# A change to a kernel

A Trainium2 kernel in raw Bass. Each change is traced through the code before it is run; then its result is given, and at the end why.

## The inputs

From the reference program:

~~~python
kernel_name = 'mk_seq_preln_d1_jaxref_r8_41d28f'
_drawn_inputs = setup_inputs
def setup_inputs(seed: int=0):
    np.random.seed(seed)
    _w = jnp.asarray
    def _L0_attn_setup():
        import jax, jax.numpy as jnp
        import numpy as np
        EMBED_DIM = 128
        NUM_HEADS = 8
        NUM_POINTS = 4
        B, N = (4, 1024)
        key = jax.random.key(seed)
        ks = jax.random.split(key, 8)
        C, H, P = (EMBED_DIM, NUM_HEADS, NUM_POINTS)
        sc = 1.0 / np.sqrt(C)
        x = jax.random.normal(ks[0], (B, N, C), dtype=jnp.float32)
        W_off = jax.random.normal(ks[1], (C, H * P * 2), dtype=jnp.float32) * sc
        b_off = jax.random.normal(ks[2], (H * P * 2,), dtype=jnp.float32) * 0.1
        W_attn = jax.random.normal(ks[3], (C, H * P), dtype=jnp.float32) * sc
        b_attn = jax.random.normal(ks[4], (H * P,), dtype=jnp.float32) * 0.1
        W_out = jax.random.normal(ks[5], (C, C), dtype=jnp.float32) * sc
        b_out = jax.random.normal(ks[6], (C,), dtype=jnp.float32) * 0.1
        return {'x': x, 'W_off': W_off, 'b_off': b_off, 'W_attn': W_attn, 'b_attn': b_attn, 'W_out': W_out, 'b_out': b_out}
    _L0_attn_in = _L0_attn_setup()
    def _L0_ffn_setup():
        import jax, jax.numpy as jnp
        import numpy as np
        B, S, D, M, E, K = (2, 256, 128, 176, 8, 2)
        key = jax.random.key(seed)
        k0, k1, k2, k3, k4 = jax.random.split(key, 5)
        scale = 0.02
        return {'x': jax.random.normal(k0, (B, S, D), dtype=jnp.float32), 'w_gate': jax.random.normal(k1, (D, E), dtype=jnp.float32) * scale, 'w_g': jax.random.normal(k2, (E, D, M), dtype=jnp.float32) * scale, 'w_u': jax.random.normal(k3, (E, D, M), dtype=jnp.float32) * scale, 'w_d': jax.random.normal(k4, (E, M, D), dtype=jnp.float32) * scale}
    _L0_ffn_in = _L0_ffn_setup()
    _d = {'L0_attn_x': _L0_attn_in['x'], 'L0_attn_W_off': _L0_attn_in['W_off'], 'L0_attn_b_off': _L0_attn_in['b_off'], 'L0_attn_W_attn': _L0_attn_in['W_attn'], 'L0_attn_b_attn': _L0_attn_in['b_attn'], 'L0_attn_W_out': _L0_attn_in['W_out'], 'L0_attn_b_out': _L0_attn_in['b_out'], 'L0_ffn_w_gate': _L0_ffn_in['w_gate'], 'L0_ffn_w_g': _L0_ffn_in['w_g'], 'L0_ffn_w_u': _L0_ffn_in['w_u'], 'L0_ffn_w_d': _L0_ffn_in['w_d']}
    _x0 = _d['L0_attn_x']
    _d['L0_attn_x'] = jax.random.normal(jax.random.fold_in(jax.random.key(seed), 1), (4, 512, 128), dtype=_x0.dtype)
    del _x0
    return _d
def setup_inputs(seed=0):
    import zlib
    import numpy as np
    out = dict(_drawn_inputs(seed))
    spreads = {}
    factors = {'L0_attn_b_attn': 4.986,
     'L0_attn_b_out': 5.002,
     'L0_ffn_w_gate': 8.0,
     'L0_ffn_w_g': 8.0,
     'L0_ffn_w_u': 8.0,
     'L0_ffn_w_d': 8.0}
    for name, (base, spread) in spreads.items():
        noise = np.random.default_rng([zlib.crc32(name.encode()), seed]).standard_normal(out[name].shape)
        drawn = base * np.exp(spread * noise) if base else spread * noise
        out[name] = jnp.asarray(drawn.astype(out[name].dtype))
    for name, factor in factors.items():
        out[name] = (out[name] * factor).astype(out[name].dtype)
    return out
~~~

## The kernel

This version passes the check below. Parts that the changes do not touch are left out, as marked.

~~~python
import concourse.bass as bass
from concourse import mybir
from contextlib import ExitStack
def deform_attn_then_moe(nc, x, w_off, b_off, w_attn, b_attn, w_out, b_out, w_gate, w_g, w_u, w_d, out):
    fp32, fp32r, bf16, i32 = (mybir.dt.float32, mybir.dt.float32r, mybir.dt.bfloat16, mybir.dt.int32)
    ALU = mybir.AluOpType
    ACT = mybir.ActivationFunctionType
    AX = mybir.AxisListType
    B, N, C = x.shape
    P = 128
    T = N // P
    NE, _, FM = w_g.shape
    HALL = NE * FM
    M = HALL // P
    HP = w_attn.shape[1]
    NP = 4
    NHD = HP // NP
    LO, HI = 16, C // 16
    JL = P // LO
    QL = HP // JL
    PIECES = 3
    GK = 2 * NE
    EPS = 1e-5
    LOWEST = -3.0e38
    LAG = 3
    NH = 3
    NS = 4
# ... lines 28 to 31 left out
    with ctx:
        def sb(name, shape, dt=fp32):
            return ctx.enter_context(nc.sbuf_tensor(name, shape, dt))
        def sem(name):
            return ctx.enter_context(nc.semaphore(name))
# ... lines 37 to 46 left out
        wgt = sb("wgt", [P, NE])
        wgt2 = sb("wgt2", [P, 2, NE], fp32r)
# ... lines 49 to 56 left out
        col = sb("col", [P, 4])
        row_n = sb("row_n", [P, HP], i32)
        seat = sb("seat", [HP, QL * JL, LO], bf16)
# ... lines 60 to 65 left out
        spread = sb("spread", [GK, HALL], fp32r)
# ... lines 67 to 94 left out
        loT = sb("loT", [HP, N], bf16)
        rep = sb("rep", [P, QL, N], bf16)
# ... lines 97 to 107 left out
        xlo = sb("xlo", [P, 2, N], fp32r)
        sc = sb("sc", [P, T, NE])
        top = sb("top", [P, T, 8])
        tkey = sb("tkey", [P, T, 8])
        kgt = sb("kgt", [P, T, NE])
        keq = sb("keq", [P, T, NE])
        key = sb("key", [P, T, NE])
        one1 = sb("one1", [P, T, NE])
        both = sb("both", [P, T, NE])
        sign = sb("sign", [P, T, NE])
        gap = sb("gap", [P, T])
        th = sb("th", [P, T])
        gs = sb("gs", [P, T, NE])
        g2 = sb("g2", [P, T, 2, NE], fp32r)
        gT = sb("gT", [GK, 2, N], fp32r)
        sg = sb("sg", [P, 2, N])
        su = sb("su", [P, 2, N])
        hh = sb("hh", [P, NH, N])
        hhi = sb("hhi", [P, NS, N], fp32r)
        hlo = sb("hlo", [P, NS, N], fp32r)
        gw = sb("gw", [P, 2, N])
        ys = sb("ys", [P, N])
        def bank(name):
            return ctx.enter_context(nc.psum_tensor(name, [P, 512], fp32))
        ps_g = [bank("ps_g0"), bank("ps_g1")]
        ps_u = [bank("ps_u0"), bank("ps_u1")]
        ps_w, ps_y = bank("ps_w"), bank("ps_y")
        ps_s = [bank("ps_s0"), bank("ps_s1")]
        ld_x = [sem(f"ld_x{b}") for b in range(B)]
        ld_p, ld_wo, ld_bo, ld_wgt = map(sem, ["ld_p", "ld_wo", "ld_bo", "ld_wgt"])
        ld_w = [sem(f"ld_w{i}") for i in range(3)]
        st_out = sem("st_out")
        pool_c, ident_ok, identb_ok, sel_ok, seat_ok, spread_ok, wcat_ok, whi_ok, wlo_ok, cwp_ok, cw_ok, wgt_ok = map(
            sem, ["pool_c", "ident_ok", "identb_ok", "sel_ok", "seat_ok", "spread_ok", "wcat_ok", "whi_ok", "wlo_ok",
                  "cwp_ok", "cw_ok", "wgt_ok"])
        dve, pool = sem("dve"), sem("pool")
        (var_ok, rs_ok, nb_ok, pr_ok, sub_ok, exp_ok, tv_ok, tp_ok, tr_ok, tbd_ok, lo_ok, wt_ok) = map(sem, [
            "var_ok", "rs_ok", "nb_ok", "pr_ok", "sub_ok", "exp_ok", "tv_ok", "tp_ok", "tr_ok", "tbd_ok", "lo_ok", "wt_ok"])
        (hi_ok, xn_ok, xnp_ok, xnT_ok, prp_ok, xb_ok, eqh_ok, aw_ok, oh_ok, look_ok, ss_ok) = map(sem, [
            "hi_ok", "xn_ok", "xnp_ok", "xnT_ok", "prp_ok", "xb_ok", "eqh_ok", "aw_ok", "oh_ok", "look_ok", "ss_ok"])
        lop_ok, loT_ok = sem("lop_ok"), sem("loT_ok")
        repp_ok, rep_ok = sem("repp_ok"), sem("rep_ok")
        (varb_ok, rsb_ok, xn2_ok, xn2p_ok, xhi_ok, xlo_ok, scp_ok, sc_ok, gap_ok, th_ok, g2_ok, gTp_ok,
         gT_ok, y_ok, yp_ok, out_ok) = map(sem, [
             "varb_ok", "rsb_ok", "xn2_ok", "xn2p_ok", "xhi_ok", "xlo_ok", "scp_ok", "sc_ok", "gap_ok",
             "th_ok", "g2_ok", "gTp_ok", "gT_ok", "y_ok", "yp_ok", "out_ok"])
        (pg_ok, pu_ok, pw_ok, gw_ok, sg_ok, su_ok, hh_ok, hhi_ok, hlo_ok, dn_ok) = map(sem, [
            "pg_ok", "pu_ok", "pw_ok", "gw_ok", "sg_ok", "su_ok", "hh_ok", "hhi_ok", "hlo_ok", "dn_ok"])
        TURNS = [(0, 1), (1, 2), (2, B)]
        PR_AT = {0: (ps_u[0], 0), 1: (ps_u[1], 0), 2: (ps_y, 0), 3: (ps_y, 256)}
        def turn(b):
            return next(i for i, (b0, b1) in enumerate(TURNS) if b < b1)
        def tiles(b0, b1):
            return slice(b0 * T, b1 * T)
        block = ctx.enter_context(nc.Block())
        @block.sync
        def _(sp):
            xv = x.rearrange("b (t p) c -> b p t c", p=P)
            sp.dma_start(xs[:, 0:T, :], xv[0]).then_inc(ld_x[0], 16)
            sp.dma_start(wp[:, 0:2 * HP], w_off).then_inc(ld_p, 16)
            sp.dma_start(wp[:, 2 * HP:3 * HP], w_attn).then_inc(ld_p, 16)
            for b in range(1, B):
                sp.dma_start(xs[:, b * T:(b + 1) * T, :], xv[b]).then_inc(ld_x[b], 16)
            sp.dma_start(raw[:, 0, :].rearrange("p (e m) -> p e m", e=NE), w_g_v).then_inc(ld_w[0], 16)
            sp.dma_start(raw[:, 1, :].rearrange("p (e m) -> p e m", e=NE), w_u_v).then_inc(ld_w[1], 16)
            sp.dma_start(raw[:, 2, :].rearrange("p (c d) -> p c d", c=M), w_d_v).then_inc(ld_w[2], 16)
            ov = out.rearrange("b (t p) c -> b p t c", p=P)
# ... lines 175 to 179 left out
        def _(eng):
# ... lines 181 to 188 left out
            eng.iota(part[:, :], pattern=[[0, 1]], base=0, channel_multiplier=1).then_inc(pool_c, 1)
            eng.iota(row_n[:, :], pattern=[[1, HP]], base=0, channel_multiplier=0).then_inc(pool_c, 1)
            eng.iota(row_hi_i[:, :, :], pattern=[[1, HI], [0, JL]], base=0, channel_multiplier=0).then_inc(pool_c, 1)
            eng.iota(rank_i[:, :], pattern=[[-1, NE]], base=NE, channel_multiplier=0).then_inc(pool_c, 1)
            eng.memset(ones[:, :], 1.0).then_inc(pool_c, 1)
            link(eng.memset(mhalf[:, :], -0.5))
# ... lines 195 to 209 left out
            def weigh_hi(b):
                eng.wait_ge(eqh_ok, b + 1)
                eng.wait_ge(wt_ok, turn(b) + 1)
                if b >= 1:
                    eng.wait_ge(ss_ok, b)
                eng.tensor_tensor(aw[:, :, :, :], eqh[:, :, :, :],
                                  wt[:, tiles(b, b + 1), :].rearrange("p t (q j) -> p (t q) j", j=JL)
                                  .unsqueeze(2).to_broadcast([P, T * QL, HI, JL]), ALU.mult).then_inc(aw_ok, 1)
            rstd(ve, mv, rs, tiles(0, 1), var_ok, 1, rs_ok)
            residual(0)
# ... lines 220 to 245 left out
        def _(act):
            act.dma_start(bp[:, 0:2 * HP], b_off.partition_broadcast(P)).then_inc(ld_p, 16)
            act.dma_start(bp[:, 2 * HP:3 * HP], b_attn.partition_broadcast(P)).then_inc(ld_p, 16)
            act.dma_start(bo[:, :], b_out.partition_broadcast(P)).then_inc(ld_bo, 16)
            act.dma_start(wgt[:, :], w_gate).then_inc(ld_wgt, 16)
            act.dma_start(wo[:, :], w_out).then_inc(ld_wo, 16)
            A = nc.scalar.activation
            def channels(b):
                act.wait_ge(xnp_ok, b + 1)
                A(xnT[:, b, :], ps_g[b % 2][:, :], ACT.Copy).then_inc(xnT_ok, 1)
            def norm1(b):
                act.wait_ge(nb_ok, 1)
                act.wait_ge(xnp_ok, b - 1)
                for t in range(b * T, (b + 1) * T):
                    A(xn[:, t % (2 * T), :], xs[:, t, :], ACT.Identity, bias=nb[:, t:t + 1], scale=rs[:, t:t + 1]
                      ).then_inc(xn_ok, 1)
            def exps(i):
                t = tiles(*TURNS[i])
                act.wait_ge(sub_ok, i + 1)
                A(ex[:, t, :, :], ex[:, t, :, :], ACT.Exp).then_inc(exp_ok, 1)
            def weights_hi(i):
                act.wait_ge(ld_w[i], 16)
                A(whi[:, i, :], raw[:, i, :], ACT.Copy).then_inc(whi_ok, 1)
            def low_T(b):
                act.wait_ge(lop_ok, b + 1)
                if b >= 1:
                    act.wait_ge(repp_ok, QL * b)
                A(loT[:, :], ps_s[1][0:HP, 0:256].bitcast(bf16), ACT.Copy).then_inc(loT_ok, 1)
            def digits(b, q0, q1):
                for q in range(q0, q1):
                    act.wait_ge(repp_ok, b * QL + q + 1)
                    if b >= 1 and q == 0:
                        act.wait_ge(oh_ok, b)
                    A(rep[:, q, :], ps_s[q % 2][:, :], ACT.Copy).then_inc(rep_ok, 1)
            def x_hi(b):
                act.wait_ge(xn2p_ok, b + 1)
                if b >= 2:
                    act.wait_ge(pu_ok, M * (b - 1))
                A(xhi[:, b % 2, :], ps_s[0][:, :], ACT.Copy).then_inc(xhi_ok, 1)
            def split(b):
                act.wait_ge(gap_ok, b + 1)
                A(th[:, :], gap[:, :], ACT.Tanh, scale=0.5).then_inc(th_ok, 1)
            def gates_T(b):
                act.wait_ge(gTp_ok, b + 1)
                if b >= 2:
                    act.wait_ge(pw_ok, M * (b - 1))
                A(gT[:, b % 2, :], ps_s[1][0:GK, :], ACT.Copy).then_inc(gT_ok, 1)
            channels(0)
            weights_hi(0)
            channels(1)
            exps(0)
            low_T(0)
            digits(0, 0, QL)
            weights_hi(1)
            norm1(2)
            exps(1)
            low_T(1)
            channels(2)
            norm1(3)
            digits(1, 0, QL)
            channels(3)
            x_hi(0)
            weights_hi(2)
            exps(2)
            act.wait_ge(ident_ok, 1)
            A(warm[:, :], ident[:, 0:1], ACT.Silu)
            split(0)
            def high(j):
                act.wait_ge(hh_ok, j + 1)
                if j >= NS:
                    act.wait_ge(dn_ok, j - NS + 1)
                A(hhi[:, j % NS, :], hh[:, j % NH, :], ACT.Copy).then_inc(hhi_ok, 1)
            def y_out(b):
                act.wait_ge(dn_ok, M * (b + 1))
                if b >= 1:
                    act.wait_ge(yp_ok, b)
                A(ys[:, :], ps_y[:, :], ACT.Copy).then_inc(y_ok, 1)
            def gate(j):
                act.wait_ge(pw_ok, j + 1)
                if j >= 2:
                    act.wait_ge(hh_ok, j - 1)
                A(gw[:, j % 2, :], ps_w[:, :], ACT.Copy).then_inc(gw_ok, 1)
            for b in range(B):
                for m in range(M):
                    k = b * M + m
                    act.wait_ge(pg_ok, k + 1)
                    if k >= 2:
                        act.wait_ge(su_ok, k - 1)
                    A(sg[:, k % 2, :], ps_g[k % 2][:, :], ACT.Silu).then_inc(sg_ok, 1)
                    if k == 1:
                        gates_T(0)
                        gate(0)
                    if k >= 1:
                        gate(k)
                        high(k - 1)
                    if m == 2 and b >= 1:
                        y_out(b - 1)
                    if b + 1 < B:
                        if m == 6:
                            x_hi(b + 1)
                        if m == 8:
                            split(b + 1)
# ... lines 348 to 359 left out
        def _(eng):
            n = [0]
            V = nc.vector
            def did(ins):
                n[0] += 1
                ins.then_inc(dve, 1)
                return n[0]
            def after(step):
                eng.wait_ge(dve, step)
            def link(ins):
                after(did(ins))
# ... lines 371 to 383 left out
            def neg_bias(t):
                eng.wait_ge(rs_ok, 3)
                V.scalar_tensor_tensor(out=nb[:, t], in0=mv[:, t, 0], scalar=-1.0, in1=rs[:, t],
                                       op0=ALU.mult, op1=ALU.mult).then_inc(nb_ok, 1)
            def norm1(b):
                eng.wait_ge(rs_ok, turn(b) + 1)
                if b >= 2:
                    eng.wait_ge(xnp_ok, b - 1)
                normalise(xn, xs, mv, rs, b, xn_ok)
            def norm2(b):
                eng.wait_ge(rsb_ok, b + 1)
                if b >= 1:
                    eng.wait_ge(xn2p_ok, b)
                normalise(xn2, x2, mvb, rsb, b, xn2_ok)
            def project(i):
                b0, b1 = TURNS[i]
                eng.wait_ge(prp_ok, b1)
                u, o = PR_AT[b0]
                nt = (b1 - b0) * T
                V.tensor_tensor(pr[:, tiles(b0, b1), :],
                                u[:, o:o + nt * 2 * HP].rearrange("p (t n) -> p t n", t=nt),
                                bcat[:, :].unsqueeze(1).to_broadcast([P, nt, 2 * HP]), ALU.add).then_inc(pr_ok, 1)
                eng.wait_ge(pr_ok, i + 1)
            step = {}
            def clamp(i):
                t = tiles(*TURNS[i])
                step["cc"] = did(V.tensor_scalar(cc[:, t, :], pr[:, t, 0:HP], C - 1.0, -float(C), ALU.min, ALU.max))
            def magnitude(i):
                t = tiles(*TURNS[i])
                after(step["cc"])
                step["ia"] = did(V.scalar_tensor_tensor(out=ia[:, t, :], in0=cc[:, t, :], scalar=-1.0,
                                                        in1=cc[:, t, :], op0=ALU.mult, op1=ALU.max))
            def to_int(i):
                t = tiles(*TURNS[i])
                after(step["ia"])
                step["ii"] = did(V.tensor_copy(ii[:, t, :], ia[:, t, :]))
                step["ng"] = did(V.tensor_scalar(ng[:, t, :], cc[:, t, :], -1.0, -float(C), ALU.is_le, ALU.mult))
            def rounded_up(i):
                t = tiles(*TURNS[i])
                after(step["ii"])
                step["ig"] = did(V.tensor_tensor(ig[:, t, :], ii[:, t, :], ia[:, t, :], ALU.is_gt))
            def wrap_by(i):
                t = tiles(*TURNS[i])
                after(step["ng"])
                step["fl"] = did(V.tensor_tensor(fl[:, t, :], ii[:, t, :], ng[:, t, :], ALU.add))
            def wrap(i):
                t = tiles(*TURNS[i])
                after(step["fl"])
                step["cc"] = did(V.tensor_tensor(cc[:, t, :], fl[:, t, :], ig[:, t, :], ALU.subtract))
            def index(i):
                t = tiles(*TURNS[i])
                after(step["cc"])
                step["ix"] = did(V.scalar_tensor_tensor(out=ix[:, t, :], in0=cc[:, t, :], scalar=-1.0,
                                                        in1=cc[:, t, :], op0=ALU.mult, op1=ALU.max))
            def high_digit(i):
                t = tiles(*TURNS[i])
                after(step["ix"])
                step["ih"] = did(V.tensor_scalar(ih[:, t, :], ix[:, t, :], 4, None, ALU.arith_shift_right))
            def both_digits(i):
                t = tiles(*TURNS[i])
                after(step["ih"])
                V.scalar_tensor_tensor(out=lo[:, t, :], in0=ih[:, t, :], scalar=-float(LO), in1=ix[:, t, :],
                                       op0=ALU.mult, op1=ALU.add).then_inc(lo_ok, 1)
                V.tensor_copy(hi[:, t, :], ih[:, t, :]).then_inc(hi_ok, 1)
            def logits(t):
                return pr[:, t, HP:2 * HP].rearrange("p t (h q) -> p t h q", q=NP)
            def points_max(i):
                t = tiles(*TURNS[i])
                step["mx"] = did(V.tensor_reduce(mx[:, t, :], logits(t), AX.X, ALU.max))
            def points_sub(i):
                t = tiles(*TURNS[i])
                after(step["mx"])
                nt = t.stop - t.start
                V.tensor_tensor(ex[:, t, :, :], logits(t), mx[:, t, :].unsqueeze(3).to_broadcast([P, nt, NHD, NP]),
                                ALU.subtract).then_inc(sub_ok, 1)
            def points_sum(i):
                t = tiles(*TURNS[i])
                eng.wait_ge(exp_ok, i + 1)
                step["sm"] = did(V.tensor_reduce(sm[:, t, :], ex[:, t, :, :], AX.X, ALU.add))
            def points_inv(i):
                t = tiles(*TURNS[i])
                after(step["sm"])
                step["sm"] = did(V.reciprocal(sm[:, t, :], sm[:, t, :]))
            def points_out(i):
                t = tiles(*TURNS[i])
                after(step["sm"])
                nt = t.stop - t.start
                V.tensor_tensor(wt[:, t, :].rearrange("p t (h q) -> p t h q", q=NP), ex[:, t, :, :],
                                sm[:, t, :].unsqueeze(3).to_broadcast([P, nt, NHD, NP]), ALU.mult
                                ).then_inc(wt_ok, 1)
            def table_in(i):
                b0, b1 = TURNS[i]
                eng.wait_ge(xnT_ok, b1)
                V.tensor_tensor(tv[:, b0:b1, :], own[:, :].unsqueeze(1).to_broadcast([P, b1 - b0, HI]),
                                xnT[:, b0:b1, 0:1].to_broadcast([P, b1 - b0, HI]), ALU.mult).then_inc(tv_ok, 1)
            def table_got(i):
                b0, b1 = TURNS[i]
                eng.wait_ge(tp_ok, i + 1)
                V.tensor_copy(tr[:, b0:b1, 0, :], ps_w[:, b0 * HI:b1 * HI].rearrange("p (b a) -> p b a", a=HI)
                              ).then_inc(tr_ok, 1)
            def table_1(i):
                b0, b1 = TURNS[i]
                eng.wait_ge(tr_ok, i + 1)
                step["t1"] = did(V.tensor_copy(t3[:, b0:b1, 0, :], tr[:, b0:b1, 0, :]))
            def table_rest(i):
                b0, b1 = TURNS[i]
                after(step["t1"])
                step["tr1"] = did(V.tensor_tensor(tr[:, b0:b1, 1, :], tr[:, b0:b1, 0, :], t3[:, b0:b1, 0, :],
                                                  ALU.subtract))
            def table_2(i):
                b0, b1 = TURNS[i]
                after(step["tr1"])
                step["t2"] = did(V.tensor_copy(t3[:, b0:b1, 1, :], tr[:, b0:b1, 1, :]))
            def table_3(i):
                b0, b1 = TURNS[i]
                after(step["t2"])
                step["t3"] = did(V.tensor_tensor(t3[:, b0:b1, 2, :], tr[:, b0:b1, 1, :], t3[:, b0:b1, 1, :],
                                                 ALU.subtract))
            def table_out(i):
                b0, b1 = TURNS[i]
                after(step["t3"])
                k = (b1 - b0) * PIECES
                V.tensor_tensor(tbd[:, b0:b1, :, :, :].rearrange("p b k a j -> p (b k) a j"),
                                own[:, :].unsqueeze(1).unsqueeze(1).to_broadcast([P, k, HI, JL]),
                                t3[:, b0:b1, :, :].rearrange("p b k a -> p (b k) a").unsqueeze(3)
                                .to_broadcast([P, k, HI, JL]), ALU.mult).then_inc(tbd_ok, 1)
            def hi_onehot(b):
                eng.wait_ge(hi_ok, turn(b) + 1)
                if b >= 1:
                    eng.wait_ge(aw_ok, b)
                V.tensor_tensor(eqh[:, :, :, :], row_hi[:, :, :].unsqueeze(1).to_broadcast([P, T * QL, HI, JL]),
                                hi[:, tiles(b, b + 1), :].rearrange("p t (q j) -> p (t q) j", j=JL)
                                .unsqueeze(2).to_broadcast([P, T * QL, HI, JL]), ALU.is_equal).then_inc(eqh_ok, 1)
            def lo_onehot(b):
                eng.wait_ge(rep_ok, QL * (b + 1))
                if b >= 1:
                    eng.wait_ge(look_ok, b * T // 2)
                V.tensor_scalar(oh[:, :, :], rep[:, :, :], col[:, 0:1], None, ALU.is_equal).then_inc(oh_ok, 1)
            def attend(b):
                eng.wait_ge(aw_ok, b + 1)
                w = QL * HI * JL
                for t in range(T):
                    if t % 2 == 0:
                        eng.wait_ge(look_ok, b * T // 2 + t // 2 + 1)
                    ins = V.tensor_tensor_reduce(junk[:, t, :], aw[:, t * QL:(t + 1) * QL, :, :]
                                                 .rearrange("p q a j -> p (q a j)"),
                                                 ps_s[t // 2][:, t % 2 * w:(t % 2 + 1) * w], 1.0, 0.0,
                                                 ALU.mult, ALU.add, ss[:, b * T + t:b * T + t + 1])
                ins.then_inc(ss_ok, 1)
            def add_attention(b):
                eng.wait_ge(ss_ok, b + 1)
                eng.wait_ge(xb_ok, b + 1)
                for u in range(b * T, (b + 1) * T):
                    ins = did(V.scalar_tensor_tensor(out=x2[:, u, :], in0=cw[:, :], scalar=ss[:, u:u + 1],
                                                     in1=xb[:, u, :], op0=ALU.mult, op1=ALU.add))
                step["x2"] = ins
            def stats2(b):
                after(step["x2"])
                stats(x2, st6b, mvb, b * T, (b + 1) * T).then_inc(varb_ok, 1)
            def x_lo(b):
                eng.wait_ge(xhi_ok, b + 1)
                if b >= 2:
                    eng.wait_ge(pu_ok, M * (b - 1))
                V.tensor_tensor(xlo[:, b % 2, :], ps_s[0][:, :], xhi[:, b % 2, :].bitcast(fp32), ALU.subtract
                                ).then_inc(xlo_ok, 1)
            def wide(v):
                return v.unsqueeze(2).to_broadcast([P, T, NE])
            def best(b):
                eng.wait_ge(scp_ok, b + 1)
                V.tensor_reduce(sc[:, :, :], ps_s[1][:, 0:T * 2 * NE].rearrange("p (t k e) -> p t e k", t=T, k=2),
                                AX.X, ALU.add).then_inc(sc_ok, 1)
                eng.wait_ge(sc_ok, b + 1)
                for t in range(T):
                    ins = V.max(top[:, t, :], sc[:, t, :])
                link(ins)
                V.tensor_tensor(gap[:, :], top[:, :, 0], top[:, :, 1], ALU.subtract).then_inc(gap_ok, 1)
                s1 = did(V.tensor_tensor(keq[:, :, :], sc[:, :, :], wide(top[:, :, 1]), ALU.is_equal))
                did(V.tensor_tensor(kgt[:, :, :], sc[:, :, :], wide(top[:, :, 1]), ALU.is_gt))
                after(s1)
                link(V.tensor_tensor(keq[:, :, :], keq[:, :, :], rank[:, :].unsqueeze(1).to_broadcast([P, T, NE]),
                                     ALU.mult))
                link(V.scalar_tensor_tensor(out=key[:, :, :], in0=kgt[:, :, :], scalar=2.0 * NE, in1=keq[:, :, :],
                                            op0=ALU.mult, op1=ALU.add))
                for t in range(T):
                    ins = V.max(tkey[:, t, :], key[:, t, :])
                link(ins)
            def chosen(b):
                did(V.tensor_tensor(both[:, :, :], key[:, :, :], wide(tkey[:, :, 1]), ALU.is_ge))
                link(V.tensor_tensor(one1[:, :, :], key[:, :, :], wide(tkey[:, :, 0]), ALU.is_ge))
                step["sign"] = did(V.scalar_tensor_tensor(out=sign[:, :, :], in0=one1[:, :, :], scalar=2.0,
                                                          in1=both[:, :, :], op0=ALU.mult, op1=ALU.subtract))
            def gates(b):
                eng.wait_ge(th_ok, b + 1)
                after(step["sign"])
                link(V.tensor_tensor(gs[:, :, :], sign[:, :, :], wide(th[:, :]), ALU.mult))
                link(V.tensor_tensor(gs[:, :, :], gs[:, :, :], both[:, :, :], ALU.add))
                if b >= 1:
                    eng.wait_ge(gTp_ok, b)
                link(V.tensor_scalar(g2[:, :, 0, :], gs[:, :, :], 0.5, None, ALU.mult))
                V.scalar_tensor_tensor(out=g2[:, :, 1, :], in0=gs[:, :, :], scalar=0.5,
                                       in1=g2[:, :, 0, :].bitcast(fp32), op0=ALU.mult, op1=ALU.subtract
                                       ).then_inc(g2_ok, 1)
            def stats1(b):
                eng.wait_ge(ld_x[b], 16)
                return stats(xs, st6, mv, b * T, (b + 1) * T)
# ... lines 589 to 607 left out
            V.tensor_scalar(sel_lo[:, :].rearrange("p (j b) -> p j b", b=LO),
                            row_n[:, 0:LO].unsqueeze(1).to_broadcast([P, JL, LO]), col[:, 0:1], None,
                            ALU.is_equal).then_inc(sel_ok, 1)
            table_in(0)
            norm1(1)
# ... lines 613 to 619 left out
            rounded_up(0)
            table_1(0)
            wrap_by(0)
            V.tensor_copy(identb[:, :], ident[:, :]).then_inc(identb_ok, 1)
            wrap(0)
            table_rest(0)
            index(0)
            table_2(0)
            high_digit(0)
            table_3(0)
            both_digits(0)
            V.tensor_scalar(seat[:, :, :], row_n[0:HP, :].unsqueeze(2).to_broadcast([HP, QL * JL, LO]),
                            col[0:HP, 3:4], None, ALU.is_equal).then_inc(seat_ok, 1)
            points_sum(0)
            hi_onehot(0)
            points_inv(0)
            table_out(0)
            points_out(0)
            did(stats1(2))
            stats1(3).then_inc(var_ok, 1)
            lo_onehot(0)
            project(1)
            clamp(1)
            points_max(1)
            magnitude(1)
            points_sub(1)
            to_int(1)
            neg_bias(tiles(2, B))
            rounded_up(1)
            table_in(1)
            wrap_by(1)
            V.tensor_copy(cw[:, :], ps_y[:, 0:C]).then_inc(cw_ok, 1)
            wrap(1)
            table_got(1)
            index(1)
            high_digit(1)
            both_digits(1)
            attend(0)
            eng.wait_ge(cw_ok, 1)
            add_attention(0)
            stats2(0)
            points_sum(1)
            table_1(1)
            hi_onehot(1)
            points_inv(1)
            points_out(1)
            norm2(0)
            table_rest(1)
            table_in(2)
            table_2(1)
            lo_onehot(1)
            table_3(1)
            x_lo(0)
            eng.wait_ge(ld_wgt, 16)
            V.tensor_copy(wgt2[:, 0, :], wgt[:, :]).then_inc(wgt_ok, 1)
            table_out(1)
            eng.wait_ge(wgt_ok, 1)
            V.tensor_tensor(wgt2[:, 1, :], wgt[:, :], wgt2[:, 0, :].bitcast(fp32), ALU.subtract).then_inc(wgt_ok, 1)
            project(2)
            points_max(2)
            points_sub(2)
            best(0)
            chosen(0)
            table_got(2)
            V.tensor_scalar(spread[:, :].rearrange("k (e m) -> k e m", e=NE),
                            row_n[0:GK, 0:NE].unsqueeze(2).to_broadcast([GK, NE, FM]), col[0:GK, 1:2], None,
                            ALU.is_equal).then_inc(spread_ok, 1)
            def emit(b):
                t = tiles(b, b + 1)
                eng.wait_ge(yp_ok, b + 1)
                V.tensor_tensor(x2[:, t, :], ps_s[0][:, :].rearrange("p (t c) -> p t c", t=T), x2[:, t, :], ALU.add
                                ).then_inc(out_ok, 1)
            def up(k):
                eng.wait_ge(sg_ok, k + 1)
                eng.wait_ge(pu_ok, k + 1)
                V.tensor_tensor(su[:, k % 2, :], sg[:, k % 2, :], ps_u[k % 2][:, :], ALU.mult).then_inc(su_ok, 1)
            def gated(k):
                eng.wait_ge(su_ok, k + 1)
                eng.wait_ge(gw_ok, k + 1)
                if k >= NH:
                    eng.wait_ge(hlo_ok, k - NH + 1)
                V.tensor_tensor(hh[:, k % NH, :], su[:, k % 2, :], gw[:, k % 2, :], ALU.mult).then_inc(hh_ok, 1)
            for b in range(B):
                for m in range(M):
                    k = b * M + m
                    if k >= 2:
                        gated(k - 1)
                    up(k)
                    if k == 0:
                        gates(0)
                        clamp(2)
                    if k == 1:
                        gated(0)
                    if b == 0:
                        if m == 0:
                            magnitude(2)
                            table_1(2)
                        if m == 1:
                            to_int(2)
                            table_rest(2)
                        if m == 2:
                            rounded_up(2)
                            wrap_by(2)
                            table_2(2)
                        if m == 3:
                            wrap(2)
                            table_3(2)
                        if m == 4:
                            index(2)
                            points_sum(2)
                        if m == 5:
                            high_digit(2)
                            points_inv(2)
                        if m == 6:
                            both_digits(2)
                            points_out(2)
                        if m == 7:
                            table_out(2)
                    if b + 1 < B:
                        if m == 1:
                            attend(b + 1)
                        if m == 2:
                            add_attention(b + 1)
                        if m == 3:
                            stats2(b + 1)
                        if m == 5:
                            norm2(b + 1)
                        if m == 6:
                            x_lo(b + 1)
                        if m == 7:
                            best(b + 1)
# ... lines 751 to 763 left out
        def _(pe):
            def mm(o, l, r, start=True, stop=True):
                return nc.tensor.matmul(o, l, r, start=start, stop=stop)
            def channels(b):
                if b >= 2:
                    pe.wait_ge(xnT_ok, b - 1)
                for t in range(T):
                    pe.wait_ge(xn_ok, b * T + t + 1)
                    last = nc.tensor.transpose(ps_g[b % 2][:, t * P:(t + 1) * P], xn[:, b % 2 * T + t, :], ident[:, :])
                last.then_inc(xnp_ok, 1)
            def project(b):
                pe.wait_ge(xnT_ok, b + 1)
                u, o = PR_AT[b]
                if b == 2:
                    pe.wait_ge(cw_ok, 1)
                for t in range(T):
                    last = mm(u[:, o + t * 2 * HP:o + (t + 1) * 2 * HP], xnT[:, b, t * P:(t + 1) * P],
                              wcat[:, :])
                last.then_inc(prp_ok, 1)
            def table(i):
                b0, b1 = TURNS[i]
                pe.wait_ge(tv_ok, i + 1)
                if i >= 1:
                    pe.wait_ge(tr_ok, i)
                mm(ps_w[:, b0 * HI:b1 * HI], sel_lo[:, :],
                   tv[:, b0:b1, :].rearrange("p b a -> p (b a)")).then_inc(tp_ok, 1)
            def turn_lo(b):
                pe.wait_ge(lo_ok, turn(b) + 1)
                if b == 1:
                    pe.wait_ge(ss_ok, 1)
                if b >= 2:
                    pe.wait_ge(sc_ok, b)
                for t in range(T):
                    last = nc.tensor.transpose(ps_s[1][0:HP, t * 64:(t + 1) * 64].bitcast(bf16),
                                               lo[:, b * T + t, :], identb[:, :])
                last.then_inc(lop_ok, 1)
            def replicate(b, q0, q1):
                for q in range(q0, q1):
                    if q == 0:
                        pe.wait_ge(loT_ok, b + 1)
                        if b == 1:
                            pe.wait_ge(ss_ok, 1)
                        if b >= 2:
                            pe.wait_ge(xlo_ok, b)
                    if q >= 2:
                        pe.wait_ge(rep_ok, b * QL + q - 1)
                    mm(ps_s[q % 2][:, :], seat[:, q * JL:(q + 1) * JL, :].rearrange("k c b -> k (c b)"), loT[:, :]
                       ).then_inc(repp_ok, 1)
            def look(b):
                pe.wait_ge(oh_ok, b + 1)
                pe.wait_ge(tbd_ok, turn(b) + 1)
                if b >= 1:
                    pe.wait_ge(gT_ok, b)
                w = HI * JL
                for t in range(T):
                    for q in range(QL):
                        at = (t % 2) * QL * w + q * w
                        for i in range(PIECES):
                            last = mm(ps_s[t // 2][:, at:at + w], oh[:, q, t * P:(t + 1) * P],
                                      tbd[:, b, i, :, :].rearrange("p a j -> p (a j)"),
                                      start=(i == 0), stop=(i == PIECES - 1))
                    if t % 2 == 1:
                        last.then_inc(look_ok, 1)
            def turn_x(b):
                if b == 0:
                    pe.wait_ge(rep_ok, 2 * QL - 1)
                if b >= 2:
                    pe.wait_ge(out_ok, b - 1)
                for t in range(T):
                    pe.wait_ge(xn2_ok, b * T + t + 1)
                    last = nc.tensor.transpose(ps_s[0][:, t * P:(t + 1) * P], xn2[:, t, :], ident[:, :])
                last.then_inc(xn2p_ok, 1)
            def scores(b):
                pe.wait_ge(xhi_ok, b + 1)
                pe.wait_ge(xlo_ok, b + 1)
                if b == 0:
                    pe.wait_ge(rep_ok, 2 * QL)
                w2 = wgt2[:, :, :].rearrange("p k e -> p (k e)")
                for t in range(T):
                    at = slice(t * 2 * NE, (t + 1) * 2 * NE)
                    mm(ps_s[1][:, at], xhi[:, b % 2, t * P:(t + 1) * P], w2, start=True, stop=False)
                    last = mm(ps_s[1][:, at], xlo[:, b % 2, t * P:(t + 1) * P], w2, start=False, stop=True)
                last.then_inc(scp_ok, 1)
            def turn_g(b):
                pe.wait_ge(g2_ok, b + 1)
                if 1 <= b < B - 1:
                    pe.wait_ge(rep_ok, (b + 2) * QL)
                for t in range(T):
                    last = nc.tensor.transpose(ps_s[1][0:GK, t * P:(t + 1) * P],
                                               g2[:, t, :, :].rearrange("p k e -> p (k e)").bitcast(fp32),
                                               ident[:, :])
                last.then_inc(gTp_ok, 1)
            def turn_y(b):
                pe.wait_ge(y_ok, b + 1)
                if b + 2 < B:
                    pe.wait_ge(ss_ok, b + 3)
                if b == B - 1:
                    pe.wait_ge(out_ok, b)
                for t in range(T):
                    last = nc.tensor.transpose(ps_s[0][:, t * P:(t + 1) * P], ys[:, t * P:(t + 1) * P], ident[:, :])
                last.then_inc(yp_ok, 1)
            pe.wait_ge(ident_ok, 1)
            channels(0)
            pe.wait_ge(wcat_ok, 2)
            project(0)
            pe.wait_ge(sel_ok, 1)
            table(0)
            channels(1)
            pe.wait_ge(pool_c, 5)
            pe.wait_ge(ld_wo, 16)
            mm(ps_y[:, 0:C], ones[:, :], wo[:, :]).then_inc(cwp_ok, 1)
            project(1)
            pe.wait_ge(identb_ok, 1)
            turn_lo(0)
            pe.wait_ge(seat_ok, 1)
            replicate(0, 0, QL)
            look(0)
            table(1)
            turn_lo(1)
            channels(2)
            replicate(1, 0, QL)
            channels(3)
            project(2)
            turn_x(0)
            project(3)
            table(2)
            pe.wait_ge(wgt_ok, 2)
            scores(0)
            def down(j):
                c = j % M
                pe.wait_ge(hhi_ok, j + 1)
                if c == 0 and j > 0:
                    pe.wait_ge(y_ok, j // M)
                wh, wl = (w[:, 2, c * P:(c + 1) * P] for w in (whi, wlo))
                mm(ps_y[:, :], wh, hhi[:, j % NS, :], start=(c == 0), stop=False)
                mm(ps_y[:, :], wl, hhi[:, j % NS, :], start=False, stop=False)
                pe.wait_ge(hlo_ok, j + 1)
                mm(ps_y[:, :], wh, hlo[:, j % NS, :], start=False, stop=(c == M - 1)).then_inc(dn_ok, 1)
            def gate(k):
                if k == 0:
                    pe.wait_ge(spread_ok, 1)
                    pe.wait_ge(tr_ok, len(TURNS))
                else:
                    pe.wait_ge(gw_ok, k)
                pe.wait_ge(gT_ok, k // M + 1)
                m = k % M
                mm(ps_w[:, :], spread[:, m * P:(m + 1) * P], gT[:, k // M % 2, :]).then_inc(pw_ok, 1)
            for b in range(B):
                for m in range(M):
                    k = b * M + m
                    xh, xl = xhi[:, b % 2, :], xlo[:, b % 2, :]
                    cols = slice(m * P, (m + 1) * P)
                    for i, (ps, ok, free) in enumerate([(ps_g, pg_ok, sg_ok), (ps_u, pu_ok, su_ok)]):
                        if k >= 2:
                            pe.wait_ge(free, k - 1)
                        elif k == 0:
                            pe.wait_ge(wlo_ok, i + 1)
                        if i == 1 and k < 2:
                            pe.wait_ge(pr_ok, k + 1)
                        mm(ps[k % 2][:, :], whi[:, i, cols], xh, start=True, stop=False)
                        mm(ps[k % 2][:, :], wlo[:, i, cols], xh, start=False, stop=False)
                        mm(ps[k % 2][:, :], whi[:, i, cols], xl, start=False, stop=True).then_inc(ok, 1)
                    if k == 1:
                        turn_g(0)
                        gate(0)
                    if k >= 1:
                        gate(k)
                    if k == LAG:
                        pe.wait_ge(wlo_ok, 3)
                        pe.wait_ge(pr_ok, 3)
                    if k >= LAG:
                        down(k - LAG)
                    if m == 3 and b >= 1:
                        turn_y(b - 1)
                    if b + 1 < B:
                        if m == 1:
                            look(b + 1)
                        if m == 6:
                            turn_x(b + 1)
                        if m == 7:
                            scores(b + 1)
                        if m == 10:
                            turn_g(b + 1)
                    if b + 2 < B:
                        if m == 7:
                            turn_lo(b + 2)
                        if m == 8:
                            replicate(b + 2, 0, 2)
                        if m == 9:
                            replicate(b + 2, 2, 4)
            for j in range(B * M - LAG, B * M):
                down(j)
            turn_y(B - 1)
_INS = ['L0_attn_x', 'L0_attn_W_off', 'L0_attn_b_off', 'L0_attn_W_attn', 'L0_attn_b_attn', 'L0_attn_W_out',
        'L0_attn_b_out', 'L0_ffn_w_gate', 'L0_ffn_w_g', 'L0_ffn_w_u', 'L0_ffn_w_d']
def kernel(**inputs):
# ... lines 960 to 965 left out
    for name in _INS:
        a = _np.ascontiguousarray(inputs[name])
        arrays[f"in_{name}_dram"] = a
        args.append(nc.dram_tensor(f"in_{name}_dram", a.shape, _mybir.dt.from_np(a.dtype), kind="ExternalInput").ap())
    shape = arrays[f"in_{_INS[0]}_dram"].shape
    args.append(nc.dram_tensor("out_0_dram", shape, _mybir.dt.float32, kind="ExternalOutput").ap())
# ... lines 972 to 975 left out
~~~

## The check

Each version is built for the chip and then run in the instruction-level simulator with its race detector on. The run must end, and the outputs must be finite and agree with the reference within bounds. A version can fail by a data race, a semaphore race, a deadlock, NaN or inf, wrong values, a read of memory that it has not written, or a refusal by the build. The simulator fills memory that was never written with NaN and refuses most reads of bytes that still belong to an earlier tile. The race detector takes semaphore waits and drains, with what follows from them, as order. Queue order serves between TensorE's matmuls and transposes, except in the row-tile case below; on another engine it does not order a compute instruction's write after an earlier compute instruction's read, whatever the distance. It also counts as data races, when nothing orders them, two engines on one PSUM bank and 32-partition quadrant, reads included; two matmuls from different row tiles of one tiling mode into one bank and quadrant; and two Pool instructions in which different Q7 cores both read or both write the same 16 partitions, the cores being counted from each operand's start partition. A wait on an engine's compute instruction covers its earlier compute instructions. Most reads of SBUF or PSUM bytes last written under another tensor's name are refused, padding included.

## Change 1, to the kernel above

~~~diff
--- before.py
+++ after.py
@@ -121,7 +121,7 @@
         g2 = sb("g2", [P, T, 2, NE], fp32r)
         gT = sb("gT", [GK, 2, N], fp32r)
         sg = sb("sg", [P, 2, N])
-        su = sb("su", [P, 2, N])
+        su = sb("su", [P, NH, N])
         hh = sb("hh", [P, NH, N])
         hhi = sb("hhi", [P, NS, N], fp32r)
         hlo = sb("hlo", [P, NS, N], fp32r)
@@ -155,6 +155,8 @@
             "pg_ok", "pu_ok", "pw_ok", "gw_ok", "sg_ok", "su_ok", "hh_ok", "hhi_ok", "hlo_ok", "dn_ok"])
         TURNS = [(0, 1), (1, 2), (2, B)]
         PR_AT = {0: (ps_u[0], 0), 1: (ps_u[1], 0), 2: (ps_y, 0), 3: (ps_y, 256)}
+        DIGITS_AT = {b: ps_s for b in range(B)}
+        DIGITS_AT[1] = ps_u
         def turn(b):
             return next(i for i, (b0, b1) in enumerate(TURNS) if b < b1)
         def tiles(b0, b1):
@@ -270,13 +272,13 @@
                 act.wait_ge(lop_ok, b + 1)
                 if b >= 1:
                     act.wait_ge(repp_ok, QL * b)
-                A(loT[:, :], ps_s[1][0:HP, 0:256].bitcast(bf16), ACT.Copy).then_inc(loT_ok, 1)
+                A(loT[:, :], DIGITS_AT[b][1][0:HP, 0:256].bitcast(bf16), ACT.Copy).then_inc(loT_ok, 1)
             def digits(b, q0, q1):
                 for q in range(q0, q1):
                     act.wait_ge(repp_ok, b * QL + q + 1)
                     if b >= 1 and q == 0:
                         act.wait_ge(oh_ok, b)
-                    A(rep[:, q, :], ps_s[q % 2][:, :], ACT.Copy).then_inc(rep_ok, 1)
+                    A(rep[:, q, :], DIGITS_AT[b][q % 2][:, :], ACT.Copy).then_inc(rep_ok, 1)
             def x_hi(b):
                 act.wait_ge(xn2p_ok, b + 1)
                 if b >= 2:
@@ -299,11 +301,12 @@
             weights_hi(1)
             norm1(2)
             exps(1)
+            channels(2)
             low_T(1)
-            channels(2)
             norm1(3)
-            digits(1, 0, QL)
+            digits(1, 0, 2)
             channels(3)
+            digits(1, 2, QL)
             x_hi(0)
             weights_hi(2)
             exps(2)
@@ -334,8 +337,11 @@
                     A(sg[:, k % 2, :], ps_g[k % 2][:, :], ACT.Silu).then_inc(sg_ok, 1)
                     if k == 1:
                         gates_T(0)
+                    if k == 2:
                         gate(0)
-                    if k >= 1:
+                        gate(1)
+                        high(0)
+                    if k >= 2:
                         gate(k)
                         high(k - 1)
                     if m == 2 and b >= 1:
@@ -632,7 +638,11 @@
                             col[0:HP, 3:4], None, ALU.is_equal).then_inc(seat_ok, 1)
             points_sum(0)
             hi_onehot(0)
+            V.tensor_scalar(spread[:, :].rearrange("k (e m) -> k e m", e=NE),
+                            row_n[0:GK, 0:NE].unsqueeze(2).to_broadcast([GK, NE, FM]), col[0:GK, 1:2], None,
+                            ALU.is_equal).then_inc(spread_ok, 1)
             points_inv(0)
+            eng.wait_ge(ld_wgt, 16)
             table_out(0)
             points_out(0)
             did(stats1(2))
@@ -650,7 +660,6 @@
             wrap_by(1)
             V.tensor_copy(cw[:, :], ps_y[:, 0:C]).then_inc(cw_ok, 1)
             wrap(1)
-            table_got(1)
             index(1)
             high_digit(1)
             both_digits(1)
@@ -659,31 +668,28 @@
             add_attention(0)
             stats2(0)
             points_sum(1)
+            table_got(1)
+            hi_onehot(1)
             table_1(1)
-            hi_onehot(1)
             points_inv(1)
             points_out(1)
             norm2(0)
             table_rest(1)
             table_in(2)
             table_2(1)
-            lo_onehot(1)
+            V.tensor_copy(wgt2[:, 0, :], wgt[:, :]).then_inc(wgt_ok, 1)
             table_3(1)
-            x_lo(0)
-            eng.wait_ge(ld_wgt, 16)
-            V.tensor_copy(wgt2[:, 0, :], wgt[:, :]).then_inc(wgt_ok, 1)
-            table_out(1)
             eng.wait_ge(wgt_ok, 1)
             V.tensor_tensor(wgt2[:, 1, :], wgt[:, :], wgt2[:, 0, :].bitcast(fp32), ALU.subtract).then_inc(wgt_ok, 1)
+            table_out(1)
+            x_lo(0)
+            lo_onehot(1)
             project(2)
             points_max(2)
             points_sub(2)
             best(0)
             chosen(0)
             table_got(2)
-            V.tensor_scalar(spread[:, :].rearrange("k (e m) -> k e m", e=NE),
-                            row_n[0:GK, 0:NE].unsqueeze(2).to_broadcast([GK, NE, FM]), col[0:GK, 1:2], None,
-                            ALU.is_equal).then_inc(spread_ok, 1)
             def emit(b):
                 t = tiles(b, b + 1)
                 eng.wait_ge(yp_ok, b + 1)
@@ -692,31 +698,32 @@
             def up(k):
                 eng.wait_ge(sg_ok, k + 1)
                 eng.wait_ge(pu_ok, k + 1)
-                V.tensor_tensor(su[:, k % 2, :], sg[:, k % 2, :], ps_u[k % 2][:, :], ALU.mult).then_inc(su_ok, 1)
+                V.tensor_tensor(su[:, k % NH, :], sg[:, k % 2, :], ps_u[k % 2][:, :], ALU.mult).then_inc(su_ok, 1)
             def gated(k):
                 eng.wait_ge(su_ok, k + 1)
                 eng.wait_ge(gw_ok, k + 1)
                 if k >= NH:
                     eng.wait_ge(hlo_ok, k - NH + 1)
-                V.tensor_tensor(hh[:, k % NH, :], su[:, k % 2, :], gw[:, k % 2, :], ALU.mult).then_inc(hh_ok, 1)
+                V.tensor_tensor(hh[:, k % NH, :], su[:, k % NH, :], gw[:, k % 2, :], ALU.mult).then_inc(hh_ok, 1)
             for b in range(B):
                 for m in range(M):
                     k = b * M + m
-                    if k >= 2:
+                    if k >= 3:
                         gated(k - 1)
                     up(k)
                     if k == 0:
                         gates(0)
+                    if k == 1:
                         clamp(2)
-                    if k == 1:
+                    if k == 2:
                         gated(0)
+                        gated(1)
                     if b == 0:
-                        if m == 0:
+                        if m == 1:
+                            table_1(2)
                             magnitude(2)
-                            table_1(2)
-                        if m == 1:
+                            table_rest(2)
                             to_int(2)
-                            table_rest(2)
                         if m == 2:
                             rounded_up(2)
                             wrap_by(2)
@@ -736,9 +743,9 @@
                         if m == 7:
                             table_out(2)
                     if b + 1 < B:
-                        if m == 1:
+                        if m == (2 if b == 0 else 1):
                             attend(b + 1)
-                        if m == 2:
+                        if m == (3 if b == 0 else 2):
                             add_attention(b + 1)
                         if m == 3:
                             stats2(b + 1)
@@ -790,24 +797,22 @@
             def turn_lo(b):
                 pe.wait_ge(lo_ok, turn(b) + 1)
                 if b == 1:
-                    pe.wait_ge(ss_ok, 1)
+                    pe.wait_ge(pr_ok, 2)
                 if b >= 2:
                     pe.wait_ge(sc_ok, b)
                 for t in range(T):
-                    last = nc.tensor.transpose(ps_s[1][0:HP, t * 64:(t + 1) * 64].bitcast(bf16),
+                    last = nc.tensor.transpose(DIGITS_AT[b][1][0:HP, t * 64:(t + 1) * 64].bitcast(bf16),
                                                lo[:, b * T + t, :], identb[:, :])
                 last.then_inc(lop_ok, 1)
             def replicate(b, q0, q1):
                 for q in range(q0, q1):
                     if q == 0:
                         pe.wait_ge(loT_ok, b + 1)
-                        if b == 1:
-                            pe.wait_ge(ss_ok, 1)
                         if b >= 2:
                             pe.wait_ge(xlo_ok, b)
                     if q >= 2:
                         pe.wait_ge(rep_ok, b * QL + q - 1)
-                    mm(ps_s[q % 2][:, :], seat[:, q * JL:(q + 1) * JL, :].rearrange("k c b -> k (c b)"), loT[:, :]
+                    mm(DIGITS_AT[b][q % 2][:, :], seat[:, q * JL:(q + 1) * JL, :].rearrange("k c b -> k (c b)"), loT[:, :]
                        ).then_inc(repp_ok, 1)
             def look(b):
                 pe.wait_ge(oh_ok, b + 1)
@@ -826,7 +831,7 @@
                         last.then_inc(look_ok, 1)
             def turn_x(b):
                 if b == 0:
-                    pe.wait_ge(rep_ok, 2 * QL - 1)
+                    pe.wait_ge(ss_ok, 1)
                 if b >= 2:
                     pe.wait_ge(out_ok, b - 1)
                 for t in range(T):
@@ -836,8 +841,6 @@
             def scores(b):
                 pe.wait_ge(xhi_ok, b + 1)
                 pe.wait_ge(xlo_ok, b + 1)
-                if b == 0:
-                    pe.wait_ge(rep_ok, 2 * QL)
                 w2 = wgt2[:, :, :].rearrange("p k e -> p (k e)")
                 for t in range(T):
                     at = slice(t * 2 * NE, (t + 1) * 2 * NE)
@@ -878,12 +881,13 @@
             pe.wait_ge(seat_ok, 1)
             replicate(0, 0, QL)
             look(0)
+            channels(2)
+            turn_lo(1)
             table(1)
-            turn_lo(1)
-            channels(2)
-            replicate(1, 0, QL)
+            project(2)
+            replicate(1, 0, 2)
             channels(3)
-            project(2)
+            replicate(1, 2, QL)
             turn_x(0)
             project(3)
             table(2)
@@ -919,14 +923,16 @@
                         elif k == 0:
                             pe.wait_ge(wlo_ok, i + 1)
                         if i == 1 and k < 2:
-                            pe.wait_ge(pr_ok, k + 1)
+                            pe.wait_ge(rep_ok, 2 * QL)
                         mm(ps[k % 2][:, :], whi[:, i, cols], xh, start=True, stop=False)
                         mm(ps[k % 2][:, :], wlo[:, i, cols], xh, start=False, stop=False)
                         mm(ps[k % 2][:, :], whi[:, i, cols], xl, start=False, stop=True).then_inc(ok, 1)
                     if k == 1:
                         turn_g(0)
+                    if k == 2:
                         gate(0)
-                    if k >= 1:
+                        gate(1)
+                    if k >= 2:
                         gate(k)
                     if k == LAG:
                         pe.wait_ge(wlo_ok, 3)
@@ -936,7 +942,7 @@
                     if m == 3 and b >= 1:
                         turn_y(b - 1)
                     if b + 1 < B:
-                        if m == 1:
+                        if m == (2 if b == 0 else 1):
                             look(b + 1)
                         if m == 6:
                             turn_x(b + 1)
~~~

### Trace

1. The hunks, in order.
 - `su` grows from 2 to NH=3 slots of 2 KiB.
 - `DIGITS_AT` sends batch 1's digits to `ps_u`, the others to `ps_s`; `low_T` and `digits` read through it.
 - ACT prologue: `channels(2)` goes before `low_T(1)`, and `digits(1)` is split around `channels(3)`.
 - ACT loop: `gate(0)`, `gate(1)` and `high(0)` move to k=2.
 - DVE prologue: `spread` and the `ld_wgt` wait move up, `table_got(1)` moves down, and the wgt2 pair, `x_lo(0)`, `table_out(1)` and `lo_onehot(1)` are permuted.
 - DVE loop: `su[k % NH]`; `gated(0)` and `gated(1)` after `up(2)`; `clamp(2)`, `magnitude(2)` and `table_1(2)` at k=1; `attend(1)` at m=2; `add_attention(1)` at m=3.
 - PE: `turn_lo(1)` waits pr_ok 2, `replicate(1)` drops its ss_ok wait, `turn_x(0)` waits ss_ok 1, `scores(0)` drops its rep_ok wait, the prologue is reordered, the first `ps_u` matmuls wait rep_ok 8, gates start at k=2, and `look(1)` is at m=2.

2. Constants: T=4, QL=4, HP=32, HI=JL=8, M=11, GK=16. `su` adds 2 KiB per partition. No PSUM bank is added, so the eight stay eight. The total cannot be formed and the growth is small.

3. Batch 1 digits in `ps_u`. Who last read these banks? DVE `project(0)` reads ps_u[0] (pr_ok 1) and `project(1)` reads ps_u[1] (pr_ok 2). `pe.wait_ge(pr_ok, 2)` precedes the transposes into ps_u[1][0:32, 0:256]. ACT copies the same 32 partitions as bf16 [32, 512] after lop_ok 2. Closed.

4. `replicate(1)`. q=0 writes ps_u[0] after loT_ok 2, and the pr_ok wait earlier on PE also covers ps_u[0]. q=1 writes ps_u[1], whose last reader `low_T(1)` is what raises loT_ok to 2. q=2 waits rep_ok 5, which is the ACT read of ps_u[0]; q=3 waits rep_ok 6, the read of ps_u[1]. ACT reads ps_u[0] while PE writes ps_u[1], so the banks differ. `loT` is overwritten only after repp_ok 4, and `rep` only after oh_ok 1. All matmuls here contract partitions 0 to 31 from row 0, and each has start=True, so no second row tile and no stale written-bit arises.

5. First loop use of `ps_u`. k=0 and k=1 wait rep_ok 8, so all four ACT copies are done. The dropped pr_ok 1 and 2 are implied by the wait in `turn_lo(1)`. Nothing else reads these banks between.

6. Does dropping rep_ok leave `ps_s` open? Between `look(0)` and `turn_x(0)` no batch 1 digit touches it now. Its reader is `attend(0)` on DVE, whose last instruction raises ss_ok to 1 and so covers the earlier three. `turn_x(0)` waits for that before writing ps_s[0], and `scores(0)`, later on PE, writes ps_s[1] under the same cover.

7. PE and ACT prologue, walked for a cycle.
 - PE: look(0), channels(2), turn_lo(1), table(1), project(2), replicate 0-1, channels(3), replicate 2-3, turn_x(0), project(3), table(2), scores(0).
 - ACT: norm1(2), exps(1), channels(2), low_T(1), norm1(3), digits 0-1, channels(3), digits 2-3, x_hi(0).
 - PE channels(2) needs xn_ok 12 from norm1(2), and ACT channels(2) then needs xnp_ok 3. exps(1) needs sub_ok 2, which DVE gives before any wait on table(1).
 - PE project(2) needs xnT_ok 3 and cw_ok 1; both come earlier. PE channels(3) needs xn_ok 16 from norm1(3), placed before digits. digits(1, 2..3) needs repp_ok 7 and 8, issued after channels(3) on both sides.
 No cycle.

8. Banks in that walk. ps_g[0] is rewritten by channels(2) after xnT_ok 1, and ps_g[1] by channels(3) after xnT_ok 2. xn slots 4..7 are rewritten by norm1(3) after xnp_ok 2. In ps_y, `project(2)` writes only after cw_ok 1. The loop's ps_g writes follow `project(2)` and `project(3)`, which waited xnT_ok 3 and 4.

9. DVE prologue. `both_digits(1)` still precedes `attend(0)`, so turn_lo(1) gets lo_ok 2. `table_got(1)` waits tp_ok 2, which PE reaches without later DVE work. table(2) waits tr_ok 2 before writing ps_w. `table_in(2)` waits xnT_ok 4 from ACT channels(3), which by step 7 needs nothing later on DVE. `x_lo(0)` waits xhi_ok 1: PE turn_x(0) needs ss_ok 1 and xn2_ok 4, both from earlier DVE lines. `lo_onehot(1)` then waits rep_ok 8. `project(2)` waits prp_ok 4, after turn_x(0) on PE. All are reachable.

10. Early `spread`. It reads row_n, already read by `seat`, and col[0:GK, 1:2]. The writer of that column is left out, but no printed line from rounded_up(0) on writes it, so a DVE writer precedes high_digit(0), and `after(step["ih"])` in both_digits(0) covers it. Had Pool written it, the wait would be in unseen lines. `wgt2` is copied after the ld_wgt wait, and its second half after wgt_ok 1. The ld_wgt DMA waits on nothing printed.

11. Loop start, k=0..3.
 - DVE: up(0), gates(0), up(1), clamp(2), table_1(2) and so on, then up(2), gated(0), gated(1).
 - PE at k=1 issues turn_g(0), which needs g2_ok 1 from gates(0). ACT at k=1 runs gates_T(0).
 - PE at k=2: gate(0) gives pw_ok 1; gate(1) waits gw_ok 1; gate(2) waits gw_ok 2.
 - ACT at k=2: Silu(2), gate(0), gate(1), high(0) waiting hh_ok 1, gate(2) waiting pw_ok 3 and hh_ok 1, high(1) waiting hh_ok 2.
 - up(2) needs sg_ok 3 and pu_ok 3, both before the gates. gated(0) and gated(1) need gw_ok 1 and 2, both before high(0).
 No cycle. Three live products fill su slots 0, 1, 2.

12. Is the reuse of `su` ordered? up(3) writes su[0], which gated(0) read on the same engine, and DVE queue order does not serve for that. up(3) waits sg_ok 4; on ACT, Silu(3) follows high(1), which waited hh_ok 2. Hence gated(0) is complete. In general Silu(k) follows high(k-2), a wait on hh_ok k-1, which covers gated(k-3): at k=20 hh_ok 19 covers gated(17), and at k=43 hh_ok 42 covers gated(40). `gw` reuse keeps `act.wait_ge(hh_ok, j - 1)`.

13. `look(1)` at m=2. It waits oh_ok 2, tbd_ok 2 and gT_ok 1, the last being the ACT read of ps_s[1]. ps_s[0] was read by x_hi and x_lo, which scores(0) awaited. `attend(1)` on DVE at k=2 gets look_ok 3 and 4. add_attention(1) runs before stats2(1) in the m=3 body, so `step["x2"]` is the new one. For b≥1 the positions are unchanged.

14. Turn 2 chains. clamp(2) sets step["cc"] before magnitude(2), table_1(2) sets "t1" before table_rest(2), and "ia" exists before to_int(2). The m=2 users come after. The `dve` counter follows program order, so every number stays right.

15. Pool's loop is left out. Its printed inputs eqh_ok, wt_ok, ss_ok and varb_ok keep their relative production order; hhi_ok 1 comes later, and ss_ok 2 now comes after hh_ok 2. down(0) at k=3 is the first PE user behind hhi_ok 1, and the look(1) that varb_ok 2 rests on is earlier on PE.

16. Forecast: no fault found on the printed lines. The riskiest access is up(3) over su[0], closed by Silu(3) behind `act.wait_ge(hh_ok, j + 1)`; next is turn_lo(1) in ps_u[1], closed by `pe.wait_ge(pr_ok, 2)`. The remaining doubt is Pool's unseen order.

Verdict before the run: it passes the check (chance of passing: 88 in 100).

### Result

The version passed the check.

## Why change 1 passed

A near version failed with a data race:

~~~text
RaceCondition: Single-core race (core 0)
READ(su) without proper synchronization with prior op WRITE(su) which is DVE instruction #172, but this READ is only synchronized with DVE instructions through #168.
Prior Instruction I-1073 : DVE TensorTensor wait:S[pu_ok]>=3 out=[dt.float32@su_set:[[1024, 128], [1, 512]]] in=[dt.float32@sg_set:[[1024, 128], [1, 512]], dt.float32@ps_u0_set:[[512, 128], [1, 512]]] op=AluOpType.mult  update:S[su_ok]++1
Current Instruction I-1076 : DVE TensorTensor wait:S[gw_ok]>=1 out=[dt.float32@hh_set:[[1536, 128], [1, 512]]] in=[dt.float32@su_set:[[1024, 128], [1, 512]], dt.float32@gw_set:[[1024, 128], [1, 512]]] op=AluOpType.mult  update:S[hh_ok]++1
~~~

From that version to this one:

~~~diff
--- before.py
+++ after.py
@@ -122,5 +122,5 @@
         gT = sb("gT", [GK, 2, N], fp32r)
         sg = sb("sg", [P, 2, N])
-        su = sb("su", [P, 2, N])
+        su = sb("su", [P, NH, N])
         hh = sb("hh", [P, NH, N])
         hhi = sb("hhi", [P, NS, N], fp32r)
@@ -699,5 +699,5 @@
                 eng.wait_ge(sg_ok, k + 1)
                 eng.wait_ge(pu_ok, k + 1)
-                V.tensor_tensor(su[:, k % 2, :], sg[:, k % 2, :], ps_u[k % 2][:, :], ALU.mult).then_inc(su_ok, 1)
+                V.tensor_tensor(su[:, k % NH, :], sg[:, k % 2, :], ps_u[k % 2][:, :], ALU.mult).then_inc(su_ok, 1)
             def gated(k):
                 eng.wait_ge(su_ok, k + 1)
@@ -705,5 +705,5 @@
                 if k >= NH:
                     eng.wait_ge(hlo_ok, k - NH + 1)
-                V.tensor_tensor(hh[:, k % NH, :], su[:, k % 2, :], gw[:, k % 2, :], ALU.mult).then_inc(hh_ok, 1)
+                V.tensor_tensor(hh[:, k % NH, :], su[:, k % NH, :], gw[:, k % 2, :], ALU.mult).then_inc(hh_ok, 1)
             for b in range(B):
                 for m in range(M):
~~~

The place most likely to break is the k=2 body, where `up(2)` now runs before `gated(0)` and `gated(1)`. Three products of `up` are then live at once: 0, 1 and 2.

The line that keeps them apart is `su = sb("su", [P, NH, N])` with NH=3, together with `su[:, k % NH, :]` in both `up` and `gated`. `up(2)` writes slot 2. `gated(0)` reads slot 0 behind su_ok 1, and `gated(1)` reads slot 1 behind su_ok 2, so each wait covers the write it needs.

The near version kept two slots. Its I-1073 waits pu_ok>=3, so it is `up(2)`, and it writes slot 2 % 2 = 0. I-1076 waits gw_ok>=1, so it is `gated(0)`, and it reads slot 0. Its su_ok 1 stands only for `up(0)`. Counting back from `up(2)` as #172, #168 is `magnitude(2)`, the last DVE instruction awaited, by `after(step["ia"])` in `to_int(2)`; hence the message's "only synchronized with DVE instructions through #168" against write #172. By program order that slot already holds product 2, so product 0 is lost even with a wait. The chip was not run.

Reuse also holds: `up(3)` over slot 0 waits sg_ok 4. Silu(3) comes after `high(1)` on ACT, which waited hh_ok 2, so `gated(0)` is complete.

The rule comes from the message and the check: same-engine order between DVE instructions needs a wait or an explicit drain. The Trainium skill's VectorE page likewise names a semaphore for a read after a write.

The trace in hindsight. Step 11 decided it: "Three live products fill su slots 0, 1, 2" is the fact that the near version lacked. Step 12 closed the reuse, and its counts recompute: Silu(20) follows `high(18)`, which waits hh_ok 19, and Silu(43) follows `high(41)`, which waits hh_ok 42. These cover `gated(17)` and `gated(40)` with one to spare.

Step 10 (the writer of `col`) and step 15 (Pool's loop) rested on left-out lines. The pass settles both for the simulator, along with the dropped ss_ok and rep_ok waits that steps 4 to 6 closed.

To carry over. When a consumer is moved behind a later producer in a rotating buffer, count the products live at that point against the slots, in the first trips too, and then find the wait that orders each slot's next write after its last read.
